# A change to a kernel

A Trainium2 kernel in Tile. Each change is traced through the code before it is run; then its result is given, and at the end why.

## The inputs

From the reference program:

~~~python
kernel_name = 'mk_decoder_postln_d2_seqx_r8_83b1b7'
~~~

The reference program's inputs, by name, type and shape:

~~~text
x: float32 [8, 128, 512]
ctx_4096: float32 [8, 128, 512]
L0_attn_Wq: float32 [512, 512]
L0_attn_bq: float32 [512]
L0_attn_Wk: float32 [512, 512]
L0_attn_bk: float32 [512]
L0_attn_Wv: float32 [512, 512]
L0_attn_bv: float32 [512]
L0_attn_Wo: float32 [512, 512]
L0_attn_bo: float32 [512]
L0_ffn_base_W: float32 [512, 512]
L0_ffn_gate_W: float32 [28, 512]
L0_ffn_lora_A: float32 [28, 8, 512]
L0_ffn_lora_B: float32 [28, 512, 8]
L1_attn_Wqkv: float32 [1536, 512]
L1_attn_q_ln_w: float32 [512]
L1_attn_q_ln_b: float32 [512]
L1_attn_k_ln_w: float32 [512]
L1_attn_k_ln_b: float32 [512]
L1_attn_Wout: float32 [512, 512]
L1_xattn_Wq: float32 [1536, 512]
L1_xattn_Wk: float32 [384, 512]
L1_xattn_Wv: float32 [384, 512]
L1_xattn_Wo: float32 [512, 1536]
L1_ffn_A: float32 [8, 16, 512]
L1_ffn_B: float32 [8, 512, 16]
L1_ffn_Wr: float32 [8, 512]
L1_ffn_br: float32 [8]
~~~

## The kernel

This version passes the check below.

~~~python
import math
from contextlib import ExitStack
import numpy as np
import concourse.bass as bass
import concourse.tile as tile
from concourse import mybir
from concourse.masks import make_identity
from concourse._compat import with_exitstack
F32 = mybir.dt.float32
AF = mybir.ActivationFunctionType
ALU = mybir.AluOpType
AX = mybir.AxisListType
PSUM = bass.MemoryType.PSUM
P = 128
B, S, D = 8, 128, 512
NC = D // P
H, HD = 32, 16
E0, R0 = 28, 8
XH, KV, XD = 16, 4, 96
G = XH // KV
H1, R1 = 8, 16
TOPK = int(2 * math.log(S))
EPS = 1e-5
SCALE = 1.0 / math.sqrt(HD)
BIG = -1e30
C_CAUSAL, C_HEAD = 0, P
N_MASK = P + 2
T_A, T_I, T_W, T_V, T_J = 0, P, 5 * P, 7 * P, 9 * P
N_DFT = 11 * P
def bc(ap, shape):
    return ap.to_broadcast(shape)
@with_exitstack
def decoder(ctx: ExitStack, tc: tile.TileContext, a: dict, out: bass.AP):
    nc = tc.nc
    glob = ctx.enter_context(tc.tile_pool(name="glob", bufs=1))
    xp = ctx.enter_context(tc.tile_pool(name="xp", bufs=10))
    wp = ctx.enter_context(tc.tile_pool(name="wp", bufs=8))
    sm = ctx.enter_context(tc.tile_pool(name="sm", bufs=4))
    ps1 = ctx.enter_context(tc.tile_pool(name="ps1", bufs=4, space=PSUM))
    ps2 = ctx.enter_context(tc.tile_pool(name="ps2", bufs=2, space=PSUM))
    def stage(name, bufs, side=None):
        return tc.tile_pool(name=name, bufs=bufs, side=side, reuse_waits="tile")
    def bank(name):
        return ps1.tile([P, 512], F32, tag="ps1", name=name)
    def banks(name):
        return ps2.tile([P, 2, 512], F32, tag="ps2", name=name)
    def weight(key):
        src = a[key]
        t = wp.tile([P, 2048], F32, tag="w", name=f"w_{key}")
        n = src.shape[1]
        nc.sync.dma_start(t[:, :n], src)
        return t
    def weight4(key):
        return weight(key).rearrange("p (c o) -> p c o", c=NC)
    ident = glob.tile([P, P], F32, tag="ident", name="ident")
    make_identity(nc, ident)
    neghalf = glob.tile([P, 1], F32, tag="neghalf", name="neghalf")
    nc.gpsimd.memset(neghalf, -0.5)
    masks = glob.tile([P, N_MASK], F32, tag="masks", name="masks")
    vecs = glob.tile([P, 2, NC], F32, tag="vecs", name="vecs")
    wf1 = glob.tile([P, NC * (H1 + H1 * R1) + D], F32, tag="wf1", name="wf1")
    one = glob.tile([1, P], F32, tag="one", name="one")
    nc.gpsimd.memset(one, 1.0)
    br = glob.tile([1, H1 + H1 * R1], F32, tag="br", name="br")
    nc.gpsimd.memset(br, 0.0)
    causal = masks[:, C_CAUSAL : C_CAUSAL + P]
    pair = masks[:, C_HEAD : C_HEAD + 2]
    def mm_acc(ps, pairs):
        n = len(pairs)
        for i, (l, r) in enumerate(pairs):
            nc.tensor.matmul(ps, lhsT=l, rhs=r, start=(i == 0), stop=(i == n - 1))
    def normalize(dst, src, name):
        st = sm.tile([P, 6], F32, tag="bnst", name=f"st_{name}")
        nc.vector.bn_stats(st, src)
        mv = sm.tile([P, 2], F32, tag="bnmv", name=f"mv_{name}")
        nc.vector.bn_aggr(mv, st)
        ve = sm.tile([P, 1], F32, tag="ve", name=f"ve_{name}")
        nc.vector.tensor_scalar(ve, mv[:, 1:2], EPS, None, ALU.add)
        rs = sm.tile([P, 1], F32, tag="rs", name=f"rs_{name}")
        nc.gpsimd.tensor_tensor(rs, ve, neghalf, ALU.pow)
        nc.vector.tensor_scalar(dst, src, mv[:, 0:1], rs, ALU.subtract, ALU.mult)
    def add_norm(x_old, ps, name):
        r = xp.tile([P, D], F32, tag="x", name=f"x_{name}")
        nc.vector.tensor_tensor(r, ps, x_old, ALU.add)
        normalize(r, r, name)
        return r
    def transposed(src, n, width, dst, name, engines):
        for i0 in range(0, n, 4):
            k = min(4, n - i0)
            pt = bank(f"pt_{name}_{i0}")
            for i in range(k):
                nc.tensor.transpose(
                    pt[:width, i * P : (i + 1) * P],
                    src[:, (i0 + i) * width : (i0 + i + 1) * width],
                    ident,
                )
            o = dst[:, i0 : i0 + k, :]
            s = pt[:width, : k * P].rearrange("w (k t) -> w k t", k=k)
            if engines[(i0 // 4) % len(engines)] == "v":
                nc.vector.tensor_copy(o, s)
            else:
                nc.scalar.copy(o, s)
    def padded(v):
        return v[:, :, 0:3:2, :]
    class Heads16:
        def __init__(self, pool, units, bias, o_dst, name):
            self.pool, self.units, self.o_dst, self.name = pool, units, o_dst, name
            s = [banks(f"s_{name}_{i}") for i in range(2)]
            for u, (qT, kbd, _) in enumerate(units):
                for r in range(4):
                    rows = slice(32 * r, 32 * r + 32)
                    nc.tensor.matmul(
                        s[r // 2][:, r % 2, u * 256 : (u + 1) * 256],
                        lhsT=qT[rows, :], rhs=kbd[rows], start=True, stop=True,
                    )
            self.e = pool.tile([P, 16, P], F32, tag="e", name=f"e_{name}", bufs=2)
            self.m = sm.tile([P, 16], F32, tag="m", name=f"m_{name}")
            self.su = sm.tile([P, 16], F32, tag="su_a", name=f"su_{name}")
            for i in range(2):
                h = slice(8 * i, 8 * i + 8)
                bias(self.e[:, h, :], s[i], 2 * i)
                nc.vector.tensor_reduce(self.m[:, h], self.e[:, h, :], AX.X, ALU.max, negate=True)
        def exps(self, half):
            for i in range(8 * half, 8 * half + 8):
                nc.scalar.activation(
                    self.e[:, i, :], self.e[:, i, :], AF.Exp,
                    bias=self.m[:, i : i + 1], accum_out=self.su[:, i : i + 1],
                )
            if half:
                rc = sm.tile([P, 16], F32, tag="rc", name=f"rc_{self.name}")
                nc.vector.reciprocal(rc, self.su)
                self.rb = self.pool.tile([P, 2, 8, HD], F32, tag="rb", name=f"rb_{self.name}", bufs=1)
                nc.gpsimd.tensor_copy(
                    self.rb.rearrange("p u (r x) d -> p u r x d", r=4),
                    bc(rc.rearrange("p (r u x) -> p u r x", r=4, u=2).unsqueeze(4), [P, 2, 4, 2, HD]),
                )
        def turn(self):
            self.pT = self.pool.tile([P, 16, P], F32, tag="pT", name=f"pT_{self.name}", bufs=1)
            for i in range(2):
                pt = banks(f"pt_{self.name}_{i}").rearrange("p r (x q) -> p (r x) q", q=P)
                for k in range(8):
                    nc.tensor.transpose(pt[:, k, :], self.e[:, 8 * i + k, :], ident)
                (nc.scalar.copy if i else nc.vector.tensor_copy)(self.pT[:, 8 * i : 8 * i + 8, :], pt)
            pr = bank(f"pr_{self.name}")
            for u in range(2):
                nc.tensor.transpose(pr[:, u * P : (u + 1) * P], self.rb[:, u].rearrange("p h d -> p (h d)"), ident)
            self.rT = self.pool.tile([P, 2, P], F32, tag="rT", name=f"rT_{self.name}", bufs=1)
            nc.scalar.copy(self.rT, pr[:, : 2 * P].rearrange("p (u q) -> p u q", u=2))
        def out(self):
            o = bank(f"o_{self.name}")
            for u, (_, _, v) in enumerate(self.units):
                v = v() if callable(v) else v
                for x in range(2):
                    for r in range(4):
                        nc.tensor.matmul(
                            o[32 * r : 32 * r + 32, u * P : (u + 1) * P],
                            lhsT=v[:, 48 * r + 16 * x : 48 * r + 16 * x + 32],
                            rhs=self.pT[:, 4 * r + 2 * u + x, :], start=(x == 0), stop=(x == 1),
                        )
            nc.vector.tensor_tensor(self.o_dst, o[:, : 2 * P].rearrange("p (u q) -> p u q", u=2), self.rT, ALU.mult)
    xs = [None] * B
    autos = ctx.enter_context(ExitStack())
    cp = autos.enter_context(stage("c0", 1, side="right"))
    attn = ctx.enter_context(ExitStack())
    ap = attn.enter_context(stage("a0", 2))
    bqkv = ap.tile([P, 2, D], F32, tag="bqkv", name="bqkv", bufs=1)
    bq4 = ap.tile([P, NC], F32, tag="bq4", name="bq4", bufs=1)
    dft = cp.tile([P, N_DFT], F32, tag="dft", name="dft")
    cts = [None] * B
    def by_columns(key):
        t = wp.tile([P, NC, NC, P], F32, tag="w", name=f"w_{key}")
        return t, [lambda f=f: nc.sync.dma_start(t[:, f], a[key][:, f]) for f in range(NC)]
    def tokens(p, parts=1):
        t = ap.tile([P, NC, 2 * P], F32, tag="xT", name=f"xT0_{p}")
        for i in range(0, NC, NC // parts):
            nc.sync.dma_start(t[:, i : i + NC // parts], a["xT"][:, p, i : i + NC // parts])
        return t
    def context(p):
        for b in (2 * p, 2 * p + 1):
            cts[b] = cp.tile([P, D], F32, tag="ct", name=f"ct_{b}", bufs=4)
            nc.sync.dma_start(cts[b], a["ctx"][b])
    wq, wq_parts = by_columns("L0_Wq")
    wk, wk_parts = by_columns("L0_Wk")
    wq_parts[0]()
    xts = [tokens(0, 2)]
    nc.sync.dma_start(vecs, a["vecs"])
    wk_parts[0]()
    nc.sync.dma_start(masks, a["masks"])
    wv = weight4("L0_Wv")
    nc.sync.dma_start(bqkv, a["L0_bvo"].partition_broadcast(P))
    for f in range(1, NC):
        wq_parts[f]()
        wk_parts[f]()
    xts.append(tokens(1))
    wo = weight4("L0_Wo")
    for b in range(B):
        xs[b] = xp.tile([P, D], F32, tag="x", name=f"x_in_{b}")
        nc.sync.dma_start(xs[b], a["x"][b])
    nc.sync.dma_start(dft, a["dft"])
    for p in range(2):
        context(p)
    wbase = weight4("F0_base")
    wlora = weight("F0_lora")
    w1q = weight4("L1_Wq")
    w1k = weight4("L1_Wk")
    nc.sync.dma_start(wf1, a["F1"])
    nc.sync.dma_start(br[:, :H1], a["F1_br"].unsqueeze(0))
    vs = {}
    def values(p, j):
        v = ap.tile([P, H // 2, 3, HD], F32, tag="v", name=f"v0_{p}_{j}", bufs=3)
        nc.gpsimd.memset(v[:, :, 1, :], 0.0)
        vs[p, j] = v
        pv = bank(f"pv0_{p}_{j}")
        mm_acc(pv, [(xts[p][:, c, j * P : (j + 1) * P], wv[:, c, :]) for c in range(NC)])
        by_head = lambda t: t.rearrange("p (a x d) -> p a x d", x=2, d=HD)
        nc.vector.tensor_tensor(padded(v), by_head(pv), by_head(bqkv[:, 0, :]), ALU.add)
    def queries_keys(p, f):
        pqk = bank(f"pqk0_{p}_{f}")
        mm_acc(pqk[:, : 2 * P], [(wq[:, f, c, :], xts[p][:, c, :]) for c in range(NC)])
        qT = ap.tile([P, 2 * P], F32, tag="qT", name=f"qT0_{p}_{f}")
        nc.scalar.activation(qT, pqk[:, : 2 * P], AF.Identity, bias=bq4[:, f : f + 1], scale=SCALE)
        mm_acc(pqk[:, 2 * P :], [(wk[:, f, c, :], xts[p][:, c, :]) for c in range(NC)])
        kbd = ap.tile([P, 2, 2 * P], F32, tag="kbd", name=f"kbd0_{p}_{f}")
        nc.vector.scalar_tensor_tensor(
            kbd,
            bc(pqk[:, 2 * P :].unsqueeze(1), [P, 2, 2 * P]),
            vecs[:, 1, f : f + 1],
            bc(pair.unsqueeze(2), [P, 2, 2 * P]),
            ALU.add,
            ALU.mult,
        )
        return qT, kbd
    def causal_bias(e, s, r0):
        nc.vector.tensor_tensor(
            e, s.rearrange("p r (x k) -> p (r x) k", k=P), bc(causal.unsqueeze(1), [P, 8, P]), ALU.add
        )
    def projection(b, oT):
        po = bank(f"po0_{b}")
        mm_acc(po, [(oT[:, b % 2, c, :], wo[:, c, :]) for c in range(NC)])
        nc.gpsimd.tensor_tensor(xs[b], xs[b], bqkv[:, 1, :], ALU.add)
        xs[b] = add_norm(xs[b], po, f"a0_{b}")
    def swapped(t):
        return t[:, 1:3, :]
    class Correlated:
        def __init__(self, p):
            self.p, self.bs, self.ex, self.ri = p, (2 * p, 2 * p + 1), [None] * 2, [None] * 2
        def spectra(self):
            ps = {}
            for n, src in (("a", xs), ("b", cts)):
                ps[n] = banks(f"p{n}_{self.p}")
                for i in range(2):
                    for h, b in enumerate(self.bs):
                        nc.tensor.matmul(
                            ps[n][64 * h : 64 * h + 64, i, :],
                            lhsT=dft[:, T_A + 64 * i : T_A + 64 * i + 64], rhs=src[b], start=True, stop=True,
                        )
                if n == "a":
                    xa = cp.tile([P, 3, D], F32, tag="sp", name=f"xa_{self.p}", bufs=2)
                    nc.scalar.copy(xa[:, 0:2, :], ps[n])
                    nc.scalar.copy(xa[:, 2, :], ps[n][:, 0, :])
            self.pr = [cp.tile([P, 2, D], F32, tag="prod", name=f"pr_{self.p}_{i}", bufs=3) for i in range(2)]
            nc.vector.tensor_tensor(self.pr[0], ps["b"], xa[:, 0:2, :], ALU.mult)
            nc.vector.tensor_tensor(self.pr[1], ps["b"], swapped(xa), ALU.mult)
        def correlate(self):
            pc = banks(f"pc_{self.p}")
            for i in range(NC):
                cols = slice(i * P, (i + 1) * P)
                for n in range(4):
                    for h in range(2):
                        rows = slice(64 * h, 64 * h + 64)
                        nc.tensor.matmul(
                            pc[:, h, cols], lhsT=self.pr[n // 2][rows, n % 2, cols],
                            rhs=dft[rows, T_I + n * P : T_I + (n + 1) * P], start=(n == 0), stop=(n == 3),
                        )
            self.co = cp.tile([P, 2, NC, P], F32, tag="co", name=f"co_{self.p}")
            nc.scalar.copy(self.co.rearrange("p h c t -> p h (c t)"), pc)
        def chosen(self, h):
            b, co = self.bs[h], self.co[:, h]
            top = sm.tile([P, NC, 8], F32, tag="top", name=f"top_{b}")
            nxt = sm.tile([P, NC, 8], F32, tag="nxt", name=f"nxt_{b}")
            wk1 = cp.tile([P, NC, P], F32, tag="wk1", name=f"wk1_{b}")
            wk2 = cp.tile([P, NC, P], F32, tag="wk2", name=f"wk2_{b}")
            for i in range(NC):
                nc.vector.max(top[:, i, :], co[:, i, :])
                nc.vector.match_replace(wk1[:, i, :], top[:, i, :], co[:, i, :], BIG)
                nc.vector.max(nxt[:, i, :], wk1[:, i, :])
            nc.vector.memset(nxt[:, :, TOPK - 8 :], BIG)
            for i in range(NC):
                nc.vector.match_replace(wk2[:, i, :], nxt[:, i, :], wk1[:, i, :], BIG)
            ex = cp.tile([P, NC, P], F32, tag="ex", name=f"ex_{b}", bufs=2)
            nc.gpsimd.tensor_tensor(ex, co, bc(top[:, :, 0:1], [P, NC, P]), ALU.subtract)
            nc.scalar.activation(ex, ex, AF.Exp)
            nc.vector.scalar_tensor_tensor(ex, wk2, BIG, ex, ALU.is_equal, ALU.mult)
            su = sm.tile([P, NC], F32, tag="su", name=f"su_{b}")
            nc.vector.tensor_reduce(su, ex, AX.X, ALU.add)
            rc = sm.tile([P, NC], F32, tag="rcw", name=f"rcw_{b}")
            nc.vector.reciprocal(rc, su)
            nc.gpsimd.tensor_tensor(ex, ex, bc(rc.unsqueeze(2), [P, NC, P]), ALU.mult)
            self.ex[h] = ex
        def shifted(self, h):
            b = self.bs[h]
            wT = cp.tile([P, NC, P], F32, tag="wT", name=f"wT_{b}")
            transposed(self.ex[h].rearrange("p c t -> p (c t)"), NC, P, wT, f"wT_{b}", "a")
            pv = banks(f"pvf_{b}")
            pw = banks(f"pw_{b}")
            for i in range(2):
                nc.tensor.matmul(
                    pv[:, i, :], lhsT=dft[:, T_V + i * P : T_V + (i + 1) * P], rhs=cts[b], start=True, stop=True
                )
            for i in range(2):
                nc.tensor.matmul(
                    pw[:, i, :], lhsT=dft[:, T_W + i * P : T_W + (i + 1) * P],
                    rhs=wT.rearrange("p c t -> p (c t)"), start=True, stop=True,
                )
            wf = cp.tile([P, 3, D], F32, tag="sp", name=f"wf_{b}", bufs=2)
            nc.scalar.copy(wf[:, 0:2, :], pw)
            nc.scalar.copy(wf[:, 2, :], pw[:, 0, :])
            vw = [cp.tile([P, 2, D], F32, tag="prod", name=f"vw_{b}_{i}", bufs=3) for i in range(2)]
            nc.vector.tensor_tensor(vw[0], pv, wf[:, 0:2, :], ALU.mult)
            nc.gpsimd.tensor_tensor(vw[0][:, 0, :], vw[0][:, 0, :], vw[0][:, 1, :], ALU.add)
            nc.vector.tensor_tensor(vw[1], pv, swapped(wf), ALU.mult)
            nc.gpsimd.tensor_tensor(vw[1][:, 0, :], vw[1][:, 1, :], vw[1][:, 0, :], ALU.subtract)
            self.ri[h] = [t[:, 0, :] for t in vw]
        def done(self, h):
            b = self.bs[h]
            po = bank(f"poc_{b}")
            mm_acc(po, [(dft[:, T_J + i * P : T_J + (i + 1) * P], self.ri[h][i]) for i in range(2)])
            xs[b] = add_norm(xs[b], po, f"c0_{b}")
        def pieces(self):
            return [
                self.spectra, None,
                self.correlate, lambda: self.chosen(0),
                lambda: self.shifted(0), lambda: self.chosen(1),
                lambda: self.done(0), lambda: self.shifted(1),
                lambda: self.done(1),
            ]
    nc.vector.tensor_scalar(bq4, vecs[:, 0, :], SCALE, None, ALU.mult)
    NP = B // 2
    steps = [(p, f) for p in range(NP) for f in range(NC)]
    begun = 2 * NC
    autos_of = [Correlated(p) for p in range(NP)]
    beside = {}
    for p in range(2):
        for i, piece in enumerate(autos_of[p].pieces()):
            if piece:
                beside.setdefault((begun + NC * p + i // 2, i % 2), []).append(piece)
    def auto(n, place):
        for piece in beside.pop((n, place), []):
            piece()
    oTs = []
    turned = prev = None
    qk = queries_keys(0, 0)
    for n, (p, f) in enumerate(steps):
        if f == 0:
            oTs.append(ap.tile([P, 2, NC, P], F32, tag="oT", name=f"oT0_{p}"))
        qT, kbd = qk
        units = []
        for j in range(2):
            toks = slice(j * P, (j + 1) * P)
            units.append((qT[:, toks], kbd[:, :, toks], lambda p=p, f=f, j=j: vs[p, j].rearrange("p a x d -> p (a x d)")[:, f * 192 : (f + 1) * 192]))
        now = Heads16(ap, units, causal_bias, oTs[p][:, :, f, :], f"a0_{p}_{f}")
        now.exps(0)
        if turned:
            turned.out()
        if n + 1 < len(steps):
            qk = queries_keys(*steps[n + 1])
        if prev:
            prev.turn()
        auto(n, 0)
        now.exps(1)
        if f < 2:
            values(p, f)
        if p and 0 < f < 3:
            projection(2 * p - 3 + f, oTs[p - 1])
        if f == 1 and p and p + 1 < NP:
            xts.append(tokens(p + 1))
        auto(n, 1)
        if n == begun + NC:
            context(2)
        turned, prev = prev, now
    assert set(beside) <= {(len(steps), 0)}
    turned.out()
    prev.turn()
    autos_of[1].done(1)
    autos_of[2].spectra()
    context(3)
    prev.out()
    autos_of[2].correlate()
    for j in range(2):
        projection(B - 2 + j, oTs[NP - 1])
    attn.close()
    w1v = weight4("L1_Wv")
    w1o = weight4("L1_Wo")
    xw = {k: weight(f"X_{k}") for k in ("k", "v")}
    layer = ctx.enter_context(ExitStack())
    fp = layer.enter_context(stage("f0", 2))
    kp = layer.enter_context(stage("a1k", 1))
    qp = layer.enter_context(stage("a1q", 2))
    NG = E0 + E0 * R0
    HG = E0 * R0 // 2
    wga = wlora[:, : NC * NG].rearrange("p (c o) -> p c o", c=NC)
    wlb = wlora[:HG, NC * NG : NC * NG + 2 * D].rearrange("p (j o) -> p j o", j=2)
    lgs = [fp.tile([P, E0 + 6], F32, tag=f"lg{i}", name=f"lg_{i}", bufs=1) for i in range(3)]
    twos = [fp.tile([P, 8], F32, tag=f"two{i}", name=f"two_{i}", bufs=1) for i in range(3)]
    for i in range(3):
        nc.gpsimd.memset(lgs[i][:, E0:], BIG)
        nc.gpsimd.memset(twos[i][:, 2:8], BIG)
    fp_tokens = {}
    def turned_for_experts(b):
        fp_tokens[b] = fp.tile([P, NC, P], F32, tag="xT", name=f"xTf0_{b}", bufs=3)
        transposed(xs[b], NC, P, fp_tokens[b], f"xTf0_{b}", "a")
    def routed(b):
        xT = fp_tokens.pop(b)
        pg = bank(f"pg_{b}")
        mm_acc(pg[:, :NG], [(xT[:, c, :], wga[:, c, :]) for c in range(NC)])
        lg, two = lgs[b % 3], twos[b % 3]
        nc.scalar.copy(lg[:, :E0], pg[:, :E0])
        top = sm.tile([P, 8], F32, tag="topg", name=f"topg_{b}")
        nc.vector.max(top, lg)
        nc.vector.tensor_copy(two[:, 0:2], top[:, 0:2])
        lr = fp.tile([P, E0 + 6], F32, tag="lr", name=f"lr_{b}")
        nc.vector.match_replace(lr, two, lg, BIG)
        gx = fp.tile([P, E0], F32, tag="gx", name=f"gx_{b}")
        nc.vector.tensor_scalar(gx, lg[:, :E0], top[:, 0:1], None, ALU.subtract)
        nc.scalar.activation(gx, gx, AF.Exp)
        nc.vector.scalar_tensor_tensor(gx, lr[:, :E0], BIG, gx, ALU.is_equal, ALU.mult)
        su = sm.tile([P, 1], F32, tag="sug", name=f"sug_{b}")
        nc.vector.tensor_reduce(su, gx, AX.X, ALU.add)
        rc = sm.tile([P, 1], F32, tag="rcg", name=f"rcg_{b}")
        nc.vector.reciprocal(rc, su)
        nc.vector.tensor_scalar(gx, gx, rc, 16.0 / R0, ALU.mult, ALU.mult)
        hs = fp.tile([P, E0, R0], F32, tag="hs", name=f"hs_{b}")
        nc.vector.tensor_tensor(
            hs, pg[:, E0:NG].rearrange("p (e r) -> p e r", e=E0), bc(gx.unsqueeze(2), [P, E0, R0]), ALU.mult
        )
        return xT, hs
    def expert_sum(b, xT, hs):
        hT = fp.tile([HG, 2, P], F32, tag="hT", name=f"hT_{b}")
        transposed(hs.rearrange("p e r -> p (e r)"), 2, HG, hT, f"hT_{b}", "a")
        po = bank(f"pof0_{b}")
        mm_acc(
            po,
            [(xT[:, c, :], wbase[:, c, :]) for c in range(NC)] + [(hT[:, j, :], wlb[:, j, :]) for j in range(2)],
        )
        xs[b] = add_norm(xs[b], po, f"f0_{b}")
    alibi = kp.tile([P, H, P], F32, tag="alibi", name="alibi")
    nc.sync.dma_start(alibi, a["alibi"])
    lnv = kp.tile([P, 4, D], F32, tag="lnv", name="lnv")
    nc.sync.dma_start(lnv, a["L1_ln"].partition_broadcast(P))
    nc.gpsimd.tensor_scalar(lnv[:, 0:2, :], lnv[:, 0:2, :], SCALE, None, ALU.mult)
    def turned_tokens(b):
        xT = qp.tile([P, NC, P], F32, tag="xT", name=f"xTa1_{b}")
        transposed(xs[b], NC, P, xT, f"xTa1_{b}", "a")
        return xT
    def normed(i, b, xT):
        n, w = (("q", w1q), ("k", w1k))[i]
        pq = bank(f"p{n}1_{b}")
        mm_acc(pq, [(xT[:, c, :], w[:, c, :]) for c in range(NC)])
        q = qp.tile([P, D], F32, tag=n, name=f"{n}1_{b}")
        nc.vector.tensor_scalar(q, pq, 8.0, -8.0, ALU.min, ALU.max)
        normalize(q, q, f"{n}1_{b}")
        nc.gpsimd.tensor_tensor(q, q, lnv[:, 2 * i, :], ALU.mult)
        nc.gpsimd.tensor_tensor(q, q, lnv[:, 2 * i + 1, :], ALU.add)
        return q
    def values(b, xT):
        pv = bank(f"pv1_{b}")
        mm_acc(pv, [(xT[:, c, :], w1v[:, c, :]) for c in range(NC)])
        v = qp.tile([P, H // 2, 3, HD], F32, tag="v", name=f"v1_{b}")
        nc.gpsimd.memset(v[:, :, 1, :], 0.0)
        nc.vector.tensor_scalar(padded(v), pv.rearrange("p (a x d) -> p a x d", x=2, d=HD), 8.0, -8.0, ALU.min, ALU.max)
        return v.rearrange("p a x d -> p (a x d)")
    def turned_both(b, q, k):
        qT = ap.tile([P, NC, P], F32, tag="qT", name=f"qT1_{b}")
        transposed(q, NC, P, qT, f"qT1_{b}", "a")
        pt = bank(f"pTk1_{b}")
        for c in range(NC):
            nc.tensor.transpose(pt[:, c * P : (c + 1) * P], k[:, c * P : (c + 1) * P], ident)
        kbd = ap.tile([P, 2, D], F32, tag="kbd", name=f"kbd1_{b}")
        nc.vector.tensor_tensor(kbd, bc(pt.unsqueeze(1), [P, 2, D]), bc(pair.unsqueeze(2), [P, 2, D]), ALU.mult)
        return qT, kbd
    def projection(b, oT):
        po = bank(f"po1_{b}")
        mm_acc(po, [(oT[:, c, :], w1o[:, c, :]) for c in range(NC)])
        xs[b] = add_norm(xs[b], po, f"a1_{b}")
    def alibi_bias(f):
        def bias(e, s, r0):
            heads = alibi[:, 8 * f : 8 * f + 16, :].rearrange("p (u r x) k -> p r u (x k)", u=2, r=4)
            nc.vector.tensor_tensor(
                e.rearrange("p (r u x) k -> p r u (x k)", r=2, u=2),
                s.rearrange("p r (u y) -> p r u y", u=2),
                heads[:, r0 : r0 + 2],
                ALU.add,
            )
        return bias
    routes = {}
    def route(b):
        routes[b] = routed(b)
    def expert(b):
        expert_sum(b, *routes[b])
    T, R, E = turned_for_experts, route, expert
    third, fourth = autos_of[2:]
    T(0)
    third.chosen(0)
    R(0)
    T(1)
    R(1)
    third.shifted(0)
    third.chosen(1)
    E(0)
    T(2)
    third.done(0)
    R(2)
    third.shifted(1)
    fourth.spectra()
    E(1)
    T(3)
    third.done(1)
    fourth.correlate()
    R(3)
    fourth.chosen(0)
    E(2)
    T(4)
    R(4)
    fourth.shifted(0)
    fourth.chosen(1)
    E(3)
    T(5)
    xT = turned_tokens(0)
    fourth.done(0)
    R(5)
    E(4)
    fourth.shifted(1)
    raw = [normed(i, 0, xT) for i in range(2)]
    E(5)
    T(6)
    R(6)
    fourth.done(1)
    autos.close()
    ap = layer.enter_context(stage("a1", 2))
    v = values(0, xT)
    xT = turned_tokens(1)
    qk = turned_both(0, *raw)
    E(6)
    T(7)
    R(7)
    NS = XD // 32
    NX = G * NS
    last_stage = ctx.enter_context(ExitStack())
    cross = [last_stage.enter_context(stage("x1a", 1, side="right"))]
    wxk = xw["k"][:, : NC * KV * XD].rearrange("p (c o) -> p c o", c=NC)
    wxv = xw["v"][:, : NC * KV * XD].rearrange("p (c o) -> p c o", c=NC)
    wqs = []
    class Front:
        def __init__(self, pr):
            self.pr = pr
            self.cT = cross[0].tile([P, NC, 2 * P], F32, tag="cT", name=f"cT_{pr}", bufs=1)
            nc.sync.dma_start(self.cT, a["ctxT"][:, pr])
            self.xT = cross[0].tile([P, NC, 2 * P], F32, tag="xT", name=f"xTx1_{pr}", bufs=1)
            self.v = cross[pr % 2].tile([P, 2, 2, KV * XD], F32, tag="v", name=f"vx_{pr}", bufs=1)
            self.pieces = [lambda: self.values(0, 0), self.tokens, lambda: self.values(0, 1)]
            self.pieces += [lambda j=j: self.values(1, j) for j in range(2)]
            self.pieces += [lambda n=n: self.keys(n) for n in range(NS)]
            self.pieces += [lambda i=i: self.queries(i) for i in range(0, NX, 2)]
        def tokens(self):
            for j in range(2):
                transposed(xs[2 * self.pr + j], NC, P, self.xT[:, :, j * P : (j + 1) * P], f"xTx1_{self.pr}_{j}", "a")
        def values(self, s, j):
            toks = slice(j * P, (j + 1) * P)
            src = self.xT if s else self.cT
            pv = bank(f"pvx_{self.pr}_{j}_{s}")
            mm_acc(pv[:, : KV * XD], [(src[:, c, toks], wxv[:, c, :]) for c in range(NC)])
            nc.vector.tensor_copy(self.v[:, j, s, :], pv[:, : KV * XD])
        def begin(self):
            self.kT = cross[1].tile([P, NS, 2, 2 * P], F32, tag="kT", name=f"kTx_{self.pr}")
            self.qT = cross[1].tile([P, NX, 2 * P], F32, tag="qT", name=f"qTx_{self.pr}")
        def keys(self, n):
            if n == 0:
                self.begin()
            pk = bank(f"pkx_{self.pr}_{n}")
            for s, src in enumerate((self.cT, self.xT)):
                mm_acc(
                    pk[:, s * 2 * P : (s + 1) * 2 * P],
                    [(wxk[:, c, n * P : (n + 1) * P], src[:, c, :]) for c in range(NC)],
                )
            nc.vector.tensor_copy(self.kT[:, n], pk.rearrange("p (s t) -> p s t", s=2))
        def queries(self, i):
            pq = bank(f"pqx_{self.pr}_{i}")
            for d in range(2):
                w = wqs[(i + d) // 4]
                cols = slice((i + d) % 4 * P, ((i + d) % 4 + 1) * P)
                mm_acc(pq[:, d * 2 * P : (d + 1) * 2 * P], [(w[:, c, cols], self.xT[:, c, :]) for c in range(NC)])
            nc.scalar.copy(self.qT[:, i : i + 2, :], pq.rearrange("p (d t) -> p d t", d=2))
        def go(self, n):
            for _ in range(min(n, len(self.pieces))):
                self.pieces.pop(0)()
    front = Front(0)
    turned = prev = oT_before = None
    for b in range(B):
        qT, kbd = qk
        v_now = v
        oT = ap.tile([P, NC, P], F32, tag="oT", name=f"oT1_{b}")
        for f in (0, 2):
            units = []
            for i in (f, f + 1):
                feats = slice(i * P, (i + 1) * P)
                units.append((qT[:, i, :], kbd[:, :, feats], v_now[:, i * 192 : (i + 1) * 192]))
            now = Heads16(ap, units, alibi_bias(f), oT[:, f : f + 2, :], f"a1_{b}_{f}")
            now.exps(0)
            if turned:
                turned.out()
            if b + 1 < B:
                if f == 0:
                    raw = [normed(0, b + 1, xT)]
                else:
                    qk = turned_both(b + 1, *raw)
            if b == 0:
                E(7) if f == 0 else None
            if b == B - 1:
                front.go(1)
            if prev:
                prev.turn()
            now.exps(1)
            if b + 1 < B:
                if f == 0:
                    raw.append(normed(1, b + 1, xT))
                else:
                    v = values(b + 1, xT)
            if b == B - 1:
                front.go(1)
            if f == 2:
                if b:
                    projection(b - 1, oT_before)
                if b + 2 < B:
                    xT = turned_tokens(b + 2)
            turned, prev = prev, now
        oT_before = oT
    turned.out()
    prev.turn()
    front.go(1)
    prev.out()
    projection(B - 1, oT)
    layer.close()
    for k in ("q0", "q1", "q2"):
        wqs.append(weight4(f"X_{k}"))
    wos = [weight(f"X_o{i}").rearrange("p (c o) -> p c o", c=4) for i in range(3)]
    with stage("x1b", 2, side="right") as ap, stage("f1", 2, side="right") as fp:
        cross.append(ap)
        NL = H1 + H1 * R1
        wra = wf1[:, : NC * NL].rearrange("p (c o) -> p c o", c=NC)
        wb = wf1[:, NC * NL :]
        class Heads8:
            def __init__(self, qT, kT, su, h0, name):
                self.su, self.h0, self.name = su, h0, name
                sc = [banks(f"s_{name}_{i}") for i in range(2)]
                for u in range(2):
                    for n in range(NS):
                        for g in range(KV):
                            rows = slice(32 * g, 32 * g + 32)
                            nc.tensor.matmul(
                                sc[g // 2][:, g % 2, u * 256 : (u + 1) * 256],
                                lhsT=qT[rows, (h0 + u) * NS + n, :], rhs=kT[rows, n], start=(n == 0), stop=(n == NS - 1),
                            )
                self.s = [t.rearrange("p g (u k) -> p (g u) k", u=2) for t in sc]
                self.m = sm.tile([P, 8], F32, tag="mx", name=f"m_{name}")
                for i in range(2):
                    nc.vector.tensor_reduce(self.m[:, 4 * i : 4 * i + 4], self.s[i], AX.X, ALU.max, negate=True)
                nc.vector.tensor_scalar(self.m, self.m, 1.0 / math.sqrt(XD), None, ALU.mult)
                self.e = ap.tile([P, 8, 2 * P], F32, tag="e", name=f"e_{name}")
            def exps(self, half):
                for i in range(4):
                    j = 4 * half + i
                    nc.scalar.activation(
                        self.e[:, j, :], self.s[half][:, i, :], AF.Exp,
                        bias=self.m[:, j : j + 1], scale=1.0 / math.sqrt(XD), accum_out=self.su[:, j : j + 1],
                    )
            def turn(self, pT):
                for g in range(KV):
                    pt = bank(f"pt_{self.name}_{g}")
                    for s in range(2):
                        for u in range(2):
                            i = 2 * s + u
                            nc.tensor.transpose(
                                pt[:, i * P : (i + 1) * P], self.e[:, 2 * g + u, s * P : (s + 1) * P], ident
                            )
                    o = pT[:, :, g, self.h0 : self.h0 + 2, :].rearrange("p s u t -> p s (u t)")
                    i = pt.rearrange("p (s x) -> p s x", s=2)
                    if g % 2 == 0:
                        nc.vector.tensor_copy(o, i)
                    else:
                        nc.scalar.copy(o, i)
        def spread(b, su):
            rc = sm.tile([P, 2, KV, 2], F32, tag="rcx", name=f"rcx_{b}")
            nc.vector.reciprocal(rc.rearrange("p x g u -> p (x g u)"), su.rearrange("p x i -> p (x i)"))
            rb = ap.tile([P, G, KV, 32], F32, tag="rb", name=f"rbx_{b}", bufs=1)
            nc.gpsimd.tensor_copy(
                rb.rearrange("p (x u) g d -> p x u g d", x=2),
                bc(rc.rearrange("p x g u -> p x u g").unsqueeze(4), [P, 2, 2, KV, 32]),
            )
            return rb
        def turned_spread(b, rb):
            pr = bank(f"prx_{b}")
            for h in range(G):
                nc.tensor.transpose(pr[:, h * P : (h + 1) * P], rb[:, h].rearrange("p g d -> p (g d)"), ident)
            rT = ap.tile([P, 512], F32, tag="rT", name=f"rTx_{b}", bufs=1)
            nc.scalar.copy(rT, pr)
            return rT
        def mixed(b, v, pT, rT, oT):
            for n in range(NS):
                po = bank(f"o_x1_{b}_{n}")
                for s in range(2):
                    for g in range(KV):
                        nc.tensor.matmul(
                            po[32 * g : 32 * g + 32, :],
                            lhsT=v[:, s, g * XD + 32 * n : g * XD + 32 * n + 32],
                            rhs=pT[:, s, g].rearrange("p h t -> p (h t)"), start=(s == 0), stop=(s == 1),
                        )
                nc.vector.tensor_tensor(oT[:, n, :], po, rT, ALU.mult)
        def projection(b, oT):
            po = bank(f"pox_{b}")
            mm_acc(
                po,
                [
                    (oT[:, n, h * P : (h + 1) * P], wos[(h * NS + n) // 4][:, (h * NS + n) % 4, :])
                    for n in range(NS)
                    for h in range(G)
                ],
            )
            xs[b] = add_norm(xs[b], po, f"x1_{b}")
        def turned_low(b):
            xT = fp.tile([P, NC, P], F32, tag="xT", name=f"xTf1_{b}")
            transposed(xs[b], NC, P, xT, f"xTf1_{b}", "a")
            return xT
        def scored(b, xT):
            pl = bank(f"pl_{b}")
            mm_acc(pl[:, :NL], [(xT[:, c, :], wra[:, c, :]) for c in range(NC)] + [(one, br)])
            m = sm.tile([P, 1], F32, tag="m1", name=f"m1_{b}")
            nc.vector.tensor_reduce(m, pl[:, :H1], AX.X, ALU.max, negate=True)
            lg = sm.tile([P, H1], F32, tag="lg1", name=f"lg1_{b}")
            su = sm.tile([P, 1], F32, tag="su1", name=f"su1_{b}")
            nc.scalar.activation(lg, pl[:, :H1], AF.Exp, bias=m, accum_out=su)
            rc = sm.tile([P, 1], F32, tag="rc1", name=f"rc1_{b}")
            nc.vector.reciprocal(rc, su)
            ls = fp.tile([P, H1, R1], F32, tag="ls", name=f"ls_{b}")
            nc.vector.scalar_tensor_tensor(
                ls, pl[:, H1:NL].rearrange("p (h r) -> p h r", h=H1), rc, bc(lg.unsqueeze(2), [P, H1, R1]), ALU.mult, ALU.mult
            )
            return ls
        def last(b, ls):
            pt = bank(f"pt_lT_{b}")
            nc.tensor.transpose(pt[:, :P], ls.rearrange("p h r -> p (h r)"), ident)
            lT = fp.tile([P, P], F32, tag="lT", name=f"lT_{b}")
            nc.scalar.mul(lT, pt[:, :P], H1 * 32.0 / R1)
            po = bank(f"pof1_{b}")
            nc.tensor.matmul(po, lhsT=lT, rhs=wb, start=True, stop=True)
            y = add_norm(xs[b], po, f"f1_{b}")
            nc.sync.dma_start(out[b], y)
        front.go(14)
        nxt = prev = None
        done, tokens_low, scores_low = [], [], []
        def low_rank():
            if done and not tokens_low:
                b = done.pop(0)
                tokens_low.append((b, turned_low(b)))
            now = tokens_low.pop(0) if tokens_low else None
            ls = scored(*now) if now else None
            if done:
                b = done.pop(0)
                tokens_low.append((b, turned_low(b)))
            if scores_low:
                last(*scores_low.pop(0))
            if now:
                scores_low.append((now[0], ls))
        mix = None
        for b in range(B):
            pr, j = divmod(b, 2)
            if j == 0 and nxt:
                front = nxt
            toks = slice(j * P, (j + 1) * P)
            su = sm.tile([P, 2, 8], F32, tag="sux", name=f"su_x1_{b}")
            for hh in range(2):
                now = Heads8(front.qT[:, :, toks], front.kT[:, :, :, toks], su[:, hh], 2 * hh, f"x1_{b}_{hh}")
                now.exps(0)
                if b >= B - 2:
                    if hh == 0:
                        low_rank()
                        prev.turn(pT)
                        rT = turned_spread(b - 1, rb)
                        now.exps(1)
                        low_rank()
                    else:
                        mix(rT)
                        pT = ap.tile([P, 2, KV, G, P], F32, tag="pT", name=f"pT_x1_{b}", bufs=1)
                        prev.turn(pT)
                        now.exps(1)
                elif hh == 0:
                    if prev:
                        prev.turn(pT)
                        rT = turned_spread(b - 1, rb)
                    now.exps(1)
                    if mix:
                        mix(rT)
                    if j == 0:
                        nxt = Front(pr + 1)
                    nxt.go(2 + j)
                else:
                    nxt.go(3)
                    pT = ap.tile([P, 2, KV, G, P], F32, tag="pT", name=f"pT_x1_{b}", bufs=1)
                    prev.turn(pT)
                    now.exps(1)
                    nxt.go(2)
                prev = now
            rb = spread(b, su)
            def mix(rT, b=b, v=front.v[:, j], pT=pT):
                oT = ap.tile([P, NS, 512], F32, tag="oT", name=f"oTx_{b}", bufs=1)
                mixed(b, v, pT, rT, oT)
                projection(b, oT)
                done.append(b)
        low_rank()
        low_rank()
        prev.turn(pT)
        rT = turned_spread(B - 1, rb)
        mix(rT)
        while done or tokens_low or scores_low:
            low_rank()
def _mask_table():
    q, k = np.arange(P)[:, None], np.arange(P)[None, :]
    t = np.zeros((P, N_MASK), np.float32)
    t[:, C_CAUSAL : C_CAUSAL + P] = np.where(k <= q, 0.0, BIG)
    t[:, C_HEAD : C_HEAD + 2] = (np.arange(P)[:, None] // HD) % 2 == np.arange(2)
    return t
def _alibi_table():
    q, k = np.arange(P)[:, None], np.arange(P)[None, :]
    slopes = np.float32(1.0) / np.power(np.float32(2.0), (np.arange(H, dtype=np.float32) + 1) * np.float32(8.0 / H))
    rel = np.where(k <= q, k - q, -1e32).astype(np.float32)
    return slopes[None, :, None] * rel[:, None, :]
def _dft_table():
    t = np.zeros((P, N_DFT), np.float64)
    s = np.arange(P)
    def waves(n, rows, freqs):
        w = 2 * np.pi * ((rows[:, None] * freqs) % n) / n
        return np.cos(w), np.sin(w)
    f = np.arange(64)
    last = (-1.0) ** s
    cos, sin = waves(S, s, f)
    sin[:, 0] = last
    t[:, T_A : T_A + 64], t[:, T_A + 64 : T_A + P] = cos, sin
    cos, sin = waves(S, f, s)
    c = np.where(f == 0, 1.0, 2.0)[:, None] / S
    parts = [c * cos, c * cos, c * sin, -c * sin]
    parts[1][0] = last / S
    for n, part in enumerate(parts):
        t[:, T_I + n * P :][:, :P] = np.concatenate([part, part])
    n = 2 * S - 1
    cos, sin = waves(n, np.arange(n), s)
    t[:, T_W : T_W + P], t[:, T_W + P : T_W + 2 * P] = cos[:S], sin[:S]
    for i, whole in enumerate((cos, sin)):
        t[: S - 1, T_V + i * P :][:, :P] = whole[: S - 1]
        t[S - 1, T_V + i * P :][:P] = whole[S - 1 :].sum(0)
    c = np.where(s == 0, 1.0, 2.0)[:, None] / n
    cos, sin = waves(n, s, s)
    t[:, T_J : T_J + P], t[:, T_J + P : T_J + 2 * P] = c * cos, c * sin
    return t.astype(np.float32)
def _rows(w):
    return np.ascontiguousarray(w.T.reshape(-1, P, w.shape[0]).transpose(1, 0, 2)).reshape(P, -1)
def _layouts(i):
    x, c = i["x"], i["ctx_4096"]
    xT = x.reshape(B // 2, 2 * P, NC, P).transpose(3, 0, 2, 1)
    cT = c.reshape(B // 2, 2 * S, NC, P).transpose(3, 0, 2, 1)
    wqkv = i["L1_attn_Wqkv"]
    cols = lambda v: v.reshape(NC, P).T
    HG = E0 * R0 // 2
    lora_b = np.zeros((P, 2 * D), np.float32)
    lora_b[:HG] = i["L0_ffn_lora_B"].transpose(0, 2, 1).reshape(2, HG, D).transpose(1, 0, 2).reshape(HG, 2 * D)
    a = {
        "x": x,
        "xT": xT,
        "ctx": c,
        "ctxT": cT,
        "masks": _mask_table(),
        "dft": _dft_table(),
        "alibi": _alibi_table(),
        "vecs": np.stack(
            [cols(i[k]) for k in ("L0_attn_bq", "L0_attn_bk")], axis=1
        ),
        "L1_ln": np.stack([i[f"L1_attn_{k}"] for k in ("q_ln_w", "q_ln_b", "k_ln_w", "k_ln_b")]),
        "L0_bvo": np.stack([i["L0_attn_bv"], i["L0_attn_bo"]]),
        "F0_base": _rows(i["L0_ffn_base_W"]),
        "F0_lora": np.concatenate(
            [_rows(np.concatenate([i["L0_ffn_gate_W"], i["L0_ffn_lora_A"].reshape(E0 * R0, D)])), lora_b], axis=1
        ),
        "F1": np.concatenate(
            [
                _rows(np.concatenate([i["L1_ffn_Wr"], i["L1_ffn_A"].reshape(H1 * R1, D)])),
                i["L1_ffn_B"].transpose(0, 2, 1).reshape(H1 * R1, D),
            ],
            axis=1,
        ),
        "F1_br": i["L1_ffn_br"],
        "L1_Wo": _rows(i["L1_attn_Wout"]),
        "X_v": _rows(i["L1_xattn_Wv"]),
    }
    for n in "qkvo":
        a[f"L0_W{n}"] = _rows(i[f"L0_attn_W{n}"])
        if n in "qk":
            a[f"L0_W{n}"] = a[f"L0_W{n}"].reshape(P, NC, NC, P).transpose(0, 2, 1, 3)
    for n, j in zip("qkv", range(3)):
        a[f"L1_W{n}"] = _rows(wqkv[j * D : (j + 1) * D])
    NS = XD // 32
    wq = i["L1_xattn_Wq"].reshape(KV, G, NS, 32, D).transpose(1, 2, 0, 3, 4).reshape(3, 512, D)
    wo = i["L1_xattn_Wo"].reshape(D, KV, G, NS, 32).transpose(0, 2, 3, 1, 4).reshape(D, 3, 512)
    for j in range(3):
        a[f"X_q{j}"] = _rows(wq[j])
        a[f"X_o{j}"] = _rows(wo[:, j])
    a["X_k"] = _rows(i["L1_xattn_Wk"].reshape(KV, NS, 32, D).transpose(1, 0, 2, 3).reshape(KV * XD, D))
    return {k: np.ascontiguousarray(v) for k, v in a.items()}
def kernel(**inputs):
    import concourse.bacc as bacc
    from concourse.bass_utils import run_bass_kernel_spmd
    arrays = _layouts({k: np.asarray(v) for k, v in inputs.items()})
    nc = bacc.Bacc("TRN2", target_bir_lowering=False, num_devices=1)
    aps = {
        k: nc.dram_tensor(f"in_{k}", v.shape, mybir.dt.from_np(v.dtype), kind="ExternalInput").ap()
        for k, v in arrays.items()
    }
    out = nc.dram_tensor("out_0", (B, S, D), F32, kind="ExternalOutput").ap()
    with tile.TileContext(nc) as tc:
        decoder(tc, aps, out)
    r = run_bass_kernel_spmd(nc, [{f"in_{k}": v for k, v in arrays.items()}], core_ids=[0])
    return r.results[0]["out_0"]
~~~

## The check

Each version is built for the chip and then run in the instruction-level simulator with its race detector on. The run must end, and the outputs must be finite and agree with the reference within bounds. A version can fail by a data race, a semaphore race, a deadlock, NaN or inf, wrong values, a read of memory that it has not written, or a refusal by the build. The simulator fills memory that was never written with NaN and refuses most reads of bytes that still belong to an earlier tile. Tile gives a tile its slot at its first write; tiles of one tag take their slots in the order in which the code first writes them, while other ready work may be reordered; a deadlock over slots is found when the kernel is built.

## Change 1, to the kernel above

~~~diff
--- before.py
+++ after.py
@@ -556,15 +556,21 @@
             self.cT = cross[0].tile([P, NC, 2 * P], F32, tag="cT", name=f"cT_{pr}", bufs=1)
             nc.sync.dma_start(self.cT, a["ctxT"][:, pr])
             self.xT = cross[0].tile([P, NC, 2 * P], F32, tag="xT", name=f"xTx1_{pr}", bufs=1)
-            self.v = cross[pr % 2].tile([P, 2, 2, KV * XD], F32, tag="v", name=f"vx_{pr}", bufs=1)
-            self.pieces = [lambda: self.values(0, 0), self.tokens, lambda: self.values(0, 1)]
+            self.v = None
+            self.pieces = [self.tokens] if pr else []
+            self.pieces += [lambda j=j: self.values(0, j) for j in range(2)]
+            self.pieces += [] if pr else [lambda: self.tokens_of(1)]
             self.pieces += [lambda j=j: self.values(1, j) for j in range(2)]
             self.pieces += [lambda n=n: self.keys(n) for n in range(NS)]
             self.pieces += [lambda i=i: self.queries(i) for i in range(0, NX, 2)]
+        def tokens_of(self, j):
+            transposed(xs[2 * self.pr + j], NC, P, self.xT[:, :, j * P : (j + 1) * P], f"xTx1_{self.pr}_{j}", "a")
         def tokens(self):
             for j in range(2):
-                transposed(xs[2 * self.pr + j], NC, P, self.xT[:, :, j * P : (j + 1) * P], f"xTx1_{self.pr}_{j}", "a")
+                self.tokens_of(j)
         def values(self, s, j):
+            if self.v is None:
+                self.v = cross[self.pr % 2].tile([P, 2, 2, KV * XD], F32, tag="v", name=f"vx_{self.pr}", bufs=1)
             toks = slice(j * P, (j + 1) * P)
             src = self.xT if s else self.cT
             pv = bank(f"pvx_{self.pr}_{j}_{s}")
@@ -636,7 +642,7 @@
         oT_before = oT
     turned.out()
     prev.turn()
-    front.go(1)
+    front.tokens_of(0)
     prev.out()
     projection(B - 1, oT)
     layer.close()
@@ -745,11 +751,13 @@
                 ls, pl[:, H1:NL].rearrange("p (h r) -> p h r", h=H1), rc, bc(lg.unsqueeze(2), [P, H1, R1]), ALU.mult, ALU.mult
             )
             return ls
-        def last(b, ls):
+        def turned_heads(b, ls):
             pt = bank(f"pt_lT_{b}")
             nc.tensor.transpose(pt[:, :P], ls.rearrange("p h r -> p (h r)"), ident)
             lT = fp.tile([P, P], F32, tag="lT", name=f"lT_{b}")
             nc.scalar.mul(lT, pt[:, :P], H1 * 32.0 / R1)
+            return lT
+        def last(b, lT):
             po = bank(f"pof1_{b}")
             nc.tensor.matmul(po, lhsT=lT, rhs=wb, start=True, stop=True)
             y = add_norm(xs[b], po, f"f1_{b}")
@@ -758,6 +766,7 @@
         nxt = prev = None
         done, tokens_low, scores_low = [], [], []
         def low_rank():
+            heads = (scores_low[0][0], turned_heads(*scores_low.pop(0))) if scores_low else None
             if done and not tokens_low:
                 b = done.pop(0)
                 tokens_low.append((b, turned_low(b)))
@@ -766,8 +775,8 @@
             if done:
                 b = done.pop(0)
                 tokens_low.append((b, turned_low(b)))
-            if scores_low:
-                last(*scores_low.pop(0))
+            if heads:
+                last(*heads)
             if now:
                 scores_low.append((now[0], ls))
         mix = None
@@ -797,11 +806,12 @@
                         prev.turn(pT)
                         rT = turned_spread(b - 1, rb)
                     now.exps(1)
+                    if j == 0:
+                        nxt = Front(pr + 1)
+                    nxt.go(1)
                     if mix:
                         mix(rT)
-                    if j == 0:
-                        nxt = Front(pr + 1)
-                    nxt.go(2 + j)
+                    nxt.go(1 + j)
                 else:
                     nxt.go(3)
                     pT = ap.tile([P, 2, KV, G, P], F32, tag="pT", name=f"pT_x1_{b}", bufs=1)
~~~

### Trace

1. The hunks in order.
 - `Front.__init__`: `self.v` becomes None. For pr=0 the pieces are values(0,0), values(0,1), tokens_of(1), values(1,0), values(1,1), keys, queries. For pr>0 they are tokens, then the four values, keys, queries. Tiles touched: `xT`, `cT`, `v` of pools x1a/x1b.
 - `tokens_of(j)` is split out of `tokens`, and `values` makes tile `v` lazily in `cross[self.pr % 2]`.
 - After the L1 attention loop, `front.go(1)` becomes `front.tokens_of(0)`.
 - `last` is split into `turned_heads` (one ps1 bank, tag `lT`) and `last` (one ps1 bank).
 - `low_rank` turns the heads at its start and calls `last(*heads)` later.
 - In the cross-attention loop, `Front(pr + 1)` and a `nxt.go(1)` move before `mix(rT)`, followed by `nxt.go(1 + j)`.

2. Piece count. NS = 96/32 = 3 and NX = 4*3 = 12, so there are 3 keys and 6 queries. For pr=0: 2+1+2+3+6 = 14. For pr>0: 1+2+2+3+6 = 14. For pr=0 the transpose of half 0 is no longer a piece. It exists only as the direct call `front.tokens_of(0)` after the loop.

3. Do the pr=0 pieces run in a workable order? The calls inside the L1 loop are `if b == B - 1: front.go(1)` before `prev.turn()`, and the same again after `now.exps(1)`. Both sit inside `for f in (0, 2)`, so b=7 makes four calls:
 - f=0, first call: pops values(0,0), which reads `cT[:, c, 0:128]`, loaded by the DMA in `__init__`.
 - f=0, second call: pops values(0,1), which reads `cT[:, c, 128:256]`, loaded.
 - f=2, first call: pops tokens_of(1), which writes `xT[:, :, 128:256]` from `xs[1]`. That `xs[1]` is the result of `projection(1, ...)` at b=2, so it is ready. This is the first write of the `xT` tile and gives it its slot.
 - f=2, second call: pops `lambda j=j: self.values(1, j)` with j=0.

4. What does values(1,0) read? `toks = slice(j * P, (j + 1) * P)` is 0:128, and `src = self.xT if s else self.cT` picks `xT`. The product `mm_acc(pv[:, : KV * XD], [(src[:, c, toks], wxv[:, c, :]) ...])` therefore reads `xT[:, c, 0:128]` for c=0..3.
 Who wrote those bytes? The only writer for pr=0 is tokens_of(0), with destination `self.xT[:, :, j * P : (j + 1) * P]` at j=0. It is called once, at `front.tokens_of(0)`, after the loop, after `turned.out()` and `prev.turn()`. In the old order the second piece, `self.tokens`, filled both halves before values(1,0) came up fourth.

5. Could reordering rescue it? Dependencies are tracked from program order. At the matmul of values(1,0) no earlier write to columns 0:128 exists, so it gets no read-after-write edge. The later tokens_of(0) copy becomes a write-after-read and is held behind the matmul. The read comes before the write on every schedule.

6. What do the bytes hold? Pool x1a is opened on the right side after `autos.close()`, where c0 was. `xT` takes 4*256*4 = 4096 bytes per partition, with `cT` 4096 and `v` 2*2*384*4 = 6144 beside it. c0 had `dft` at 1408*4 = 5632 bytes, four `ct` tiles at 2048 each, and `sp` and `prod` slots at 6144 and 4096 each, so x1a's three tiles fall within space c0 occupied. The half most likely holds finite bytes of an old c0 tile, not fresh NaN. The slot now belongs to `xT`, whose half was never written, so the access is a read of unwritten or foreign bytes. Were it let through, `vx_0[:, 0, 1, :]` would be wrong for token block 0.

7. Remaining places. values(1,1) runs first in `front.go(14)`, after both halves are written, and the keys and queries too. Lazy `v`: values(0,0) creates it for pr=0, and `v=front.v[:, j]` in `mix` is evaluated in the pair loop after the fill, so it is never None there.

8. Per-pair counts for `nxt`. Even b: 1+1+3+2 = 7. Odd b: 1+2+3+2 = 8. The total of 15 covers 14, as before (2+5+3+5 = 15).
 Is `v` of pr+1 overwritten too early? At b=2, Front(2) uses `cross[0]` with bufs=1, and `vx_0` is last read by mix of b=1 in that same step. The call before `mix` is only `self.tokens`, which touches `xT`; values(0,0) follows `mix`. A first write of `vx_2` thus comes in program order after the last read of `vx_0`. The `cT` DMA and the `xT` copies of Front(2) come after all pieces of Front(1), popped by the end of b=1, so those single slots have no later reader.

9. `low_rank`. The tuple evaluates `scores_low[0][0]` before the `pop(0)`, so b is right. `lT` and `ls` have two slots, and each `ls` is read by its transpose before the next `scored` writes. `pt_lT` frees its bank after `nc.scalar.mul`, and `pof1` is taken later, so no slot cycle forms. `heads` is None when the list is empty, and the closing while loop still drains.

10. Forecast. The only fault found is certain on every schedule: the fourth `front.go(1)` at b=7 runs values(1,0) on `xT[:, :, 0:128]` before `tokens_of(0)` has written it. Nothing in the other hunks fails earlier. The simulator should refuse this read of bytes not written for this tile. Wrong values would be the second possibility if the stale c0 bytes were accepted.

Verdict before the run: it reads memory that it has not written, or goes out of bounds (chance of passing: 3 in 100).

### Result

The version read memory that it had not written, or went out of bounds.

~~~text
RuntimeError: Attempt to read data for sbuf tensor xTx1_0_3119 (id: 510) accessed memory that's potentially conflicting with
  - wk1_7_2781 (line 281, id: 430)
~~~

## Trying a fix

Steps 3 and 4 found it: the fourth `front.go(1)` reads columns 0:128 of `xTx1_0` unwritten. Those bytes, or some of them, still belong to `wk1_7`, made in `chosen` (line 281). Running block 1 first keeps `front.tokens_of(0)` where the change put it.

~~~diff
--- before.py
+++ after.py
@@ -561,5 +561,5 @@
             self.pieces += [lambda j=j: self.values(0, j) for j in range(2)]
             self.pieces += [] if pr else [lambda: self.tokens_of(1)]
-            self.pieces += [lambda j=j: self.values(1, j) for j in range(2)]
+            self.pieces += [lambda j=j: self.values(1, j) for j in (range(2) if pr else (1, 0))]
             self.pieces += [lambda n=n: self.keys(n) for n in range(NS)]
             self.pieces += [lambda i=i: self.queries(i) for i in range(0, NX, 2)]
~~~

The fourth piece becomes values(1,1), whose columns 128:256 tokens_of(1) has just written; values(1,0) opens `front.go(14)`, after `front.tokens_of(0)`. The list keeps 14 pieces, four popped in the loop and ten after it, and no tile or pool size changes. The remaining risk is a second fault hidden in the lazy `v` or the reordered `low_rank`; the slot orders traced there look sound, so a pass is likely. Chance of passing: 90 in 100.

The patched version passed the check.

The run confirms that swapping the two `values(1, j)` pieces for pr=0 removes the refused read, and that no second fault showed in the simulator; the patched version was not run on a chip. It cures the fault: each half is written before its readers in program order, so Tile has a write for each of them to wait for. Every part of the change stays, and only which block's values piece runs fourth differs. The `low_rank` and `Front(pr + 1)` hunks were tested only together.

## Why change 1 failed

The simulator's rule decides the case: for most reads, this matmul's among them, bytes must be written under their own tile before they are read, and a first write to one half of a tile does not cover the other half.

Before the change `self.tokens` was the second piece for pr=0 and filled both halves in one call, so every `values(1, j)` followed it, wherever the pops fell.

A chip would be harmed too (not run). The matmul of values(1,0) has no earlier write of half 0 to wait for, so it takes leftover bytes into `vx_0[:, 0, 1, :]`, and the values for batch 0 are wrong.

The trace in hindsight. The right cause was reached before the run. Steps 3 and 4 decided it and hold, and so do the counts of steps 2 and 8: 14 pieces for every front, and calls that ask for 7 + 8 = 15 pieces over each pair of batches that fills a next front. Step 6's guess that an old c0 tile lay there is borne out, and its doubt whether stale bytes would be let through is settled: the simulator refused the read. The lazy `v` tile, the early `Front(pr + 1)` and the `turned_heads` split of steps 7 to 9 also stand in the patched version, which passed. Step 7's order of the last two values pieces is now swapped for pr=0.

To carry over. When a step that fills a whole tile is split into halves and one half is moved out of a queue of pieces, count the pops at each call site and check that every piece reading that half comes after its writer.
